# A change to a kernel

A Trainium2 kernel in raw Bass. Each change is traced through the code before it is run; then its result is given, and at the end why.

## The inputs

The reference program's inputs, by name, type and shape:

~~~text
x: float32 [16, 128, 512]
ctx_1024: float32 [16, 2048, 512]
L0_xattn_Wq: float32 [512, 512]
L0_xattn_bq: float32 [512]
L0_xattn_Wk: float32 [512, 32]
L0_xattn_bk: float32 [32]
L0_xattn_Wv: float32 [512, 32]
L0_xattn_bv: float32 [32]
L0_xattn_Wo: float32 [512, 512]
L0_xattn_bo: float32 [512]
L0_attn_Ww: float32 [512, 512]
L0_attn_Wr: float32 [512, 512]
L0_attn_decay: float32 [4]
L0_attn_log_alpha: float32 [4]
L0_ffn_Wg: float32 [512, 16]
L0_ffn_w1: float32 [16, 512, 2048]
L0_ffn_w2: float32 [16, 2048, 512]
~~~

## The kernel

This version passes the check below. Parts that the changes do not touch are left out, as marked.

~~~python
from contextlib import ExitStack
import numpy as np
import concourse.bass as bass
from concourse import mybir
F32, F32R, U32 = mybir.dt.float32, mybir.dt.float32r, mybir.dt.uint32
ALU, ACT, AX = mybir.AluOpType, mybir.ActivationFunctionType, mybir.AxisListType
P = 128
B, S, D = 16, 2048, 512
NH, HD = 16, 32
DC = D // P
KB = S // P
HG = NH // 4
DH = 4
CH = 64
E, F = 16, 2048
FT = F // P
CAP = (B * P + E - 1) // E
ROWS = E * CAP
EPS = 1e-5
# ... lines 20 to 25 stand in the diff
        self.sem, self.per, self.n = sem, None, 0
class Stage:
    def __init__(self, name, lanes, events, clock=0.0):
        self.name, self.lanes, self.events, self.t, self.steps = name, lanes, events, clock, []
    def at(self, t):
        assert t >= self.t - 1e-9, (self.name, self.t, t)
        self.t = t
    def step(self, eng, fn, name=None, after=(), lane=None, by=1):
        if lane is None:
            lane = self.lanes[(self.name, eng)]
        if name is not None:
            lane.n += by
            assert name not in self.events, name
            self.events[name] = (lane, lane.n)
        self.steps.append((self.t, eng, fn, name is not None and (lane, by), tuple(after)))
    def dma(self, eng, fn, name, lane, after=()):
        self.step(eng, fn, name, after, lane, 16)
def issue(e, eng, parts, events, bases=None):
    merged = sorted(((s[0], n, j, s, b) for n, (st, b) in enumerate(parts)
                     for j, s in enumerate(st.steps)), key=lambda m: m[:3])
    for _, _, _, (_, on, fn, mark, after), b in merged:
        if on != eng:
            continue
        need = {}
        for a in after:
# ... lines 51 to 64 left out
def first_pipeline(nc, T, keep):
    with ExitStack() as ctx:
        def sb(name, shape, dt=F32):
            return ctx.enter_context(nc.sbuf_tensor(name, shape, dt))
        def lane(name):
            return Lane(ctx.enter_context(nc.semaphore(name)))
        bank = [ctx.enter_context(nc.psum_tensor(f"bank{i}", [P, 512], F32)) for i in range(8)]
        A_BANK, B_BANK, PV_BANK, T_BANK, KV_BANK, POST = bank[0:2], bank[2:4], bank[4], bank[5], bank[6], bank[7]
        cst = sb("cst", [P, NCONST, P])
        ident = cst[:, C_IDENT, :]
# ... lines 75 to 105 stand in the diff
        ss, rn = sb("ss", [P, DH]), sb("rn", [P, DH])
        lg, eg, oh, oh2 = (sb(n, [P, E]) for n in ("lg", "eg", "oh", "oh2"))
        before = sb("before", [P, E])
        sc = sb("sc", [P, 12])
        sidx = sb("sidx", [P, 1], U32)
        gidx_all, gate_all = keep
        lanes = {(s, e): lane(f"{s}_{e}") for s in ("prep", "attn", "max", "post") for e in ("pe", "dve", "act", "pool")}
        L_ctx = [lane(f"ctx_in{c}") for c in range(4)]
        L_x, L_xr, L_x2, L_scat = lane("x_in"), lane("xr_in"), lane("x2_out"), lane("scatter_out")
        L_mrow = [lane(f"mrow_dma{g}") for g in range(HG)]
# ... lines 116 to 119 left out
        def scatter(e):
            e.tensor_tensor(pad_pool[:], mhalf[:, 0:1], mhalf[:, 0:1], ALU.mult)
            return e.indirect_dma_start(
                out=T["disp"][:], out_offset=bass.IndirectOffsetOnAxis(ap=sidx[:, 0:1], axis=0), in_=xn3[:],
                in_offset=None)
        def transposes(e, out, src, n=4, m=P):
            for j in range(n):
                i = e.transpose(out[0:m, j * P:(j + 1) * P], src(j), ident)
            return i
        def copy(on, e, out, in_):
            return e.copy(out, in_) if on == "act" else e.tensor_copy(out, in_)
        load = Stage("load", lanes, ev)
        for c in range(4):
            load.at(8.0 * c + 19.5)
            load.dma("sp", lambda e, b, c=c: e.dma_start(cx[c][:], T["ctx"][bass.ds(b, 1)].rearrange(
                "o (p c k) d -> c p (o k) d", c=4, k=4)[c]), f"ctx{c}", L_ctx[c],
                after=[(f"T{4 * c + 3}", 1)])
# ... lines 137 to 143 stand in the diff
            st.step("pool", lambda e, b: e.tensor_tensor(rs1[:, 0:1], mv1[:, 1:2], eps[:, 0:1], ALU.add), "ve1", ["mv1"])
            st.step("pool", lambda e, b: e.tensor_tensor(rs1[:, 1:2], rs1[:, 0:1], mhalf[:, 0:1], ALU.pow), "rs1",
                    ["ve1"])
            st.at(3.5)
            st.step("dve", lambda e, b: e.tensor_scalar(xn[:], xin[:], mv1[:, 0:1], rs1[:, 1:2], ALU.subtract,
# ... lines 149 to 155 stand in the diff
            def q_proj(e, b):
                for c in range(DC):
# ... lines 158 to 164 stand in the diff
            q4, qf4 = q3[:], qf[:].rearrange("p (h d) -> p h d", h=NH)
            qh = q4.bitcast(F32R)
            st.step("dve", lambda e, b: e.tensor_copy(qh[:, :, 0:HD], qf4), "qh0", ["qf", ("qTp3", 1)])
            st.step("act", lambda e, b: e.copy(qh[:, :, HD:2 * HD], qf4), "qh", ["qf", ("qTp3", 1)])
            st.step("dve", lambda e, b: e.tensor_tensor(q4[:, :, 2 * HD:3 * HD], qf4, q4[:, :, 0:HD], ALU.subtract),
                    "ql", ["qh0"])
            for g in range(HG):
                st.at(9.0 + g)
                st.step("pe", lambda e, b, g=g: transposes(e, T_BANK, lambda j: q3[:, 4 * g + j, :], 4, 3 * HD),
                        f"qTp{g}", ["qh", "ql", "xnT" if g == 0 else f"qT{g - 1}"])
                st.at(9.3 + g)
                on = "act" if g % 2 else "dve"
                st.step(on, lambda e, b, g=g, on=on: copy(on, e, qT[q][0:3 * HD, g * 512:(g + 1) * 512], T_BANK[0:3 * HD, :]),
                        f"qT{g}", [f"qTp{g}", (f"B{UNITS - 1}", 2)])
# ... lines 179 to 223 stand in the diff
                use = 17 * g + n
                a = A_BANK[use % 2]
                prev = 17 * g + n - 2
                w = [f"A_free{prev}"] if prev >= 0 else [(f"A_free{prev + 17 * HG}", 1)]
                if n < 16:
                    h, c = divmod(n, 4)
                    st.at(t0 + 0.7 * n)
# ... lines 231 to 237 stand in the diff
                else:
                    st.step("dve", lambda e, b: e.tensor_reduce(
                        mneg[:], mpart[g % 2][:].rearrange("p (h c) -> p h c", h=4), AX.X, ALU.max, negate=True),
                        f"mneg{g}", [f"A_free{use - 1}", (f"A{17 * g - 1}", 0) if g else (f"A{17 * HG - 1}", 1)])
                    st.at(t0 + 0.7 * n + 0.8)
                    st.step("pe", lambda e, b, a=a: e.transpose(a[0:4, 0:P], mneg[:], ident), f"A{use}",
                            w + [f"mneg{g}"])
                    st.at(t0 + 0.7 * n + 1.0)
                    st.step("act", lambda e, b, a=a: e.copy(mrow[g % 2][:], a[0:4, 0:P]), f"A_free{use}",
                            [f"A{use}", (f"mrow{g - 2}", 0) if g > 1 else (f"mrow{g + 2}", 1)])
                    st.dma("sp", lambda e, b: e.dma_start(
                        qT[q][3 * HD:3 * HD + 1, g * 512:(g + 1) * 512].bitcast(F32).rearrange(
                            "o (h t) -> o h t", h=4), mrow[g % 2][:].bitcast(F32)), f"mrow{g}", L_mrow[g], after=[f"A_free{use}"])
        def attn_steps(st, q):
            mine = []
            for g in range(HG):
                for k in range(KB):
                    u = g * KB + k
                    def scores(st=st, g=g, k=k, u=u):
                        w = [f"exp{u - 2}"] if u > 1 else [(f"exp{u - 2 + UNITS}", 1)]
                        if k == 0:
                            w += [f"mrow{g}"]
                        st.step("pe", lambda e, b: e.matmul(
                            B_BANK[u % 2][:], kT[q][0:3 * HD + 1, k * P:(k + 1) * P],
# ... lines 262 to 291 stand in the diff
        def heads(ap, n=DH):
            return ap.rearrange("p (h t) -> p h t", h=n)
        def post_steps(st, q):
            hop = [2.2]
            def pe(fn, name, after=()):
                st.at(hop[0])
                st.step("pe", fn, name, list(after))
                hop[0] += 0.45
            def then(eng, fn, name, after=()):
                st.at(max(st.t, hop[0]))
                st.step(eng, fn, name, list(after))
            def gap(n=0.85):
                hop[0] = max(hop[0], st.t) + n
            def norm(src, dst, stt, mv, rs, tag, dep, war):
                then("dve", lambda e, b: e.bn_stats(stt[:], src[:]), "st" + tag, [dep])
                then("dve", lambda e, b: aggregate(e, mv[:], stt[:]), "mv" + tag, ["st" + tag])
                then("pool", lambda e, b: e.tensor_tensor(rs[:, 0:1], mv[:, 1:2], eps[:, 0:1], ALU.add), "ve" + tag,
# ... lines 309 to 312 left out
                then("dve", lambda e, b: e.tensor_scalar(dst[:], src[:], mv[:, 0:1], rs[:, 1:2], ALU.subtract,
                                                         ALU.mult), "xn" + tag, ["mv" + tag, "rs" + tag] + war)
                gap(0.6)
            def project(name, lhs, w, after):
                def f(e, b):
                    for c in range(DC):
                        i = e.matmul(POST[:], lhs[:, c * P:(c + 1) * P], w[:, c, :], start=c == 0, stop=c == DC - 1)
                    return i
                pe(f, name, after)
            def per_head(name, lhs, rhs, after):
                def f(e, b):
                    for h in range(DH):
                        i = e.matmul(POST[:, h * P:(h + 1) * P], lhs(h), rhs(h), start=True, stop=True)
                    return i
                pe(f, name, after)
            def cut(t):
# ... lines 329 to 335 stand in the diff
            then("act", lambda e, b: e.copy(oT1[:], POST[:]), "oT1", ["oT1p"])
            gap()
            project("x1p", oT1, wo, ["oT1"])
            then("dve", lambda e, b: e.tensor_tensor(x1[:], POST[:], xr[:], ALU.add), "x1", ["x1p", "xb"])
            norm(x1, xn2, st2, mv2, rs2, "2", "x1", [])
            then("pool", lambda e, b: e.tensor_tensor(x12[:], x1[:], xn2[:], ALU.add), "x12", ["xn2"])
            pe(lambda e, b: transposes(e, POST, cut(xn2)), "xn2Tp", ["xn2"])
            then("act", lambda e, b: e.copy(xn2T[:], POST[:]), "xn2T", ["xn2Tp"])
            then("dve", lambda e, b: e.tensor_tensor(rk[:], xn2[:], xn2[:], ALU.mult), "sq", ["xn2"])
            then("dve", lambda e, b: e.tensor_reduce(ss[:], heads(rk[:]), AX.X, ALU.add), "ss", ["sq"])
# ... lines 346 to 348 left out
            then("dve", lambda e, b: e.tensor_tensor(heads(rk[:]), heads(xn2[:]),
                                                     rn[:].unsqueeze(2).to_broadcast([P, DH, P]), ALU.mult),
                 "rk", ["rn", "ss"])
            gap(0.3)
            project("Vp", xn2T, ww, ["xn2T"])
            then("act", lambda e, b: e.copy(V[:], POST[:]), "V", ["Vp"])
            gap()
            pe(lambda e, b: transposes(e, POST, cut(rk)), "rkTp", ["rk", "V"])
            then("act", lambda e, b: e.copy(rkT[:, :, 1:P + 1], heads(POST[:])), "rkT", ["rkTp"])
# ... lines 358 to 368 stand in the diff
            gap(1.4)
            per_head("Ip", lambda h: rkT[:, h, 0:P], lambda h: rkT[:, h, 1:P + 1], ["XT1a"])
            then("dve", lambda e, b: e.tensor_tensor(IT[:], POST[:], decI[:].rearrange("p h t -> p (h t)"),
                                                     ALU.mult), "IT", ["Ip"])
            gap()
            xs, xts, last = "X1", "XT1", "IT"
            for lv in range(6):
                s = 2 << lv
                per_head(f"Yp{s}", cut(MT), cut(X), ["MT", xs, last])
                then("dve", lambda e, b, lv=lv: e.tensor_tensor(
                    heads(Y[:]), heads(POST[:]), cst[:, C_LEVEL + lv, :].unsqueeze(1).to_broadcast([P, DH, P]),
                    ALU.mult), f"Y{s}", [f"Yp{s}"])
                gap()
                if s < CH:
                    per_head(f"Zp{s}", cut(XT), cut(Y), [f"Y{s}", xts])
                    then("dve", lambda e, b: e.tensor_tensor(X[:], X[:], POST[:], ALU.subtract), f"X{s}",
                         [f"Zp{s}"])
                    gap()
                per_head(f"ZTp{s}", cut(Y), cut(XT), [f"Y{s}", xts] + ([f"X{s}"] if s < CH else []))
                then("dve", lambda e, b: e.tensor_tensor(XT[:], XT[:], POST[:], ALU.subtract), f"XT{s}",
                     [f"ZTp{s}"])
                gap()
                xs, xts, last = f"X{s}", f"XT{s}", f"XT{s}"
            per_head("Vnp", cut(XT), cut(V), ["XT64"])
            then("act", lambda e, b: e.copy(Vn[:], POST[:]), "Vn", ["Vnp"])
            gap()
            per_head("oT2p", cut(Vn), cut(IT), ["Vn"])
            then("act", lambda e, b: e.copy(oT2[:], POST[:]), "oT2", ["oT2p"])
            gap()
            project("x2p", oT2, wr, ["oT2"])
            then("dve", lambda e, b: e.tensor_tensor(x2[:], POST[:], x12[:], ALU.add), "x2",
                 ["x2p", "x12", ("x2out", 1)])
            st.dma("sp", lambda e, b: e.dma_start(T["x2"][bass.ds(b, 1)].rearrange("o p d -> p (o d)"), x2[:]),
                   "x2out", L_x2, after=["x2"])
            norm(x2, xn3, st3, mv3, rs3, "3", "x2", [("scat", 1)])
            pe(lambda e, b: transposes(e, POST, cut(xn3)), "xn3Tp", ["xn3"])
            then("act", lambda e, b: e.copy(xn3T[:], POST[:]), "xn3T", ["xn3Tp"])
            gap()
            def logits(e, b):
                for c in range(DC):
                    i = e.matmul(POST[:, 0:E], xn3T[:, c * P:(c + 1) * P], wg[:, c, :], start=c == 0,
                                 stop=c == DC - 1)
                return i
            pe(logits, "lgp", ["xn3T"])
            then("dve", lambda e, b: e.tensor_copy(lg[:], POST[:, 0:E]), "lg0", ["lgp"])
            then("dve", lambda e, b: e.tensor_reduce(sc[:, 0:1], lg[:], AX.X, ALU.max, negate=True), "lmax",
                 ["lg0", ("eg", 1)])
            then("act", lambda e, b: e.activation(eg[:], lg[:], ACT.Exp, bias=sc[:, 0:1],
                                                  accum_out=sc[:, 1:2]), "eg", ["lmax", ("gate", 1)])
            then("dve", lambda e, b: e.tensor_reduce(sc[:, 2:3], eg[:], AX.X, ALU.max), "emax", ["eg"])
            then("dve", lambda e, b: e.scalar_tensor_tensor(oh2[:], eg[:], sc[:, 2:3], iota[:], ALU.is_ge, ALU.mult),
                 "cand", ["emax"])
            then("dve", lambda e, b: e.tensor_reduce(sc[:, 3:4], oh2[:], AX.X, ALU.min), "best", ["cand"])
# ... lines 422 to 424 left out
            def places(e, b):
                e.matmul(POST[:, 0:E], cst[:, C_UPPER, :], oh[:], start=True, stop=False)
                return e.matmul(POST[:, 0:E], cst[:, C_ONES, :], before[:], start=False, stop=True)
            pe(places, "locp", ["oh", "lg0", ("before", 1)])
            then("dve", lambda e, b: e.tensor_tensor(oh2[:], POST[:, 0:E], oh[:], ALU.mult), "lg", ["locp"])
            then("dve", lambda e, b: e.tensor_tensor(before[:], before[:], oh[:], ALU.add), "before", ["locp"])
            then("dve", lambda e, b: e.tensor_reduce(sc[:, 4:5], oh2[:], AX.X, ALU.add), "loc", ["lg"])
# ... lines 432 to 435 left out
            then("dve", lambda e, b: e.tensor_scalar(sc[:, 7:8], sc[:, 3:4], float(CAP), float(E * CAP), ALU.mult,
                                                     ALU.add), "row0", ["best"])
            then("dve", lambda e, b: e.tensor_tensor(sc[:, 8:9], sc[:, 7:8], sc[:, 6:7], ALU.add), "row",
                 ["row0", "locc"])
            then("dve", lambda e, b: e.tensor_tensor(sc[:, 9:10], sc[:, 8:9], cst[:, C_DUMP, 0:1], ALU.subtract),
                 "d0", ["row"])
            then("dve", lambda e, b: e.scalar_tensor_tensor(sc[:, 10:11], sc[:, 9:10], sc[:, 5:6],
                                                            cst[:, C_DUMP, 0:1], ALU.mult, ALU.add), "d1",
# ... lines 444 to 446 left out
            then("dve", lambda e, b: e.reciprocal(sc[:, 11:12], sc[:, 1:2]), "ginv", ["eg"])
            then("dve", lambda e, b: e.tensor_tensor(gate_all[:, bass.ds(b, 1)], sc[:, 11:12], sc[:, 5:6],
                                                     ALU.mult), "gate", ["ginv", "valid"])
            st.dma("pool", lambda e, b: scatter(e), "scat", L_scat, after=["sidx", "xn3"])
        pre, att_st, post = {}, {}, {}
        all_lanes = list(lanes.values()) + L_ctx + [L_x, L_xr, L_x2, L_scat] + L_mrow
        for q in (0, 1):
# ... lines 454 to 463 left out
            for g in range(1, HG):
# ... lines 465 to 470 left out
        def parts(i, known):
            out = []
            for off, sts in ((2, lambda q: [load]), (1, lambda q: [pre[q]]), (0, lambda q: att_st[q]),
                             (-1, lambda q: [post[q]])):
                if known is not None:
                    b = known + off
                    if not 0 <= b < B:
                        continue
                    out += [(s, b) for s in sts(b % 2)]
                else:
                    reg, d = i
                    out += [(s, (reg, d + off)) for s in sts((d + off) % 2)]
            return out
        s_w, s_c, s_setup, s_zero = (ctx.enter_context(nc.semaphore(n)) for n in
# ... lines 485 to 491 stand in the diff
            with e.Fori(2, B - 3, 2) as r:
                bases = {}
                for d in (0, 1):
                    issue(e, eng, parts((r, d), None), ev, bases)
            for i in (B - 2, B - 1, B):
# ... lines 497 to 499 left out
        def _(e):
            e.dma_start(cst[:], T["consts"]).then_inc(s_c, 16)
            for dst, src in ((iota[:], T["iota"]), (decay[:], T["decay"]), (lalpha[:], T["log_alpha"])):
                e.dma_start(dst, src).then_inc(s_c, 16)
            for dst, src in ((wq, "Wq"), (wkv[:, :, 0:HD], "Wk"), (wkv[:, :, HD:2 * HD], "Wv"), (wo, "Wo"),
                             (ww, "WwT"), (wr, "WrT"), (wg, "Wg")):
                e.dma_start(dst[:] if src not in ("Wk", "Wv") else dst,
# ... lines 507 to 514 stand in the diff
            run(e, "sp")
            for l in all_lanes:
                if l.per:
                    e.wait_ge(l.sem, B * l.per)
        @block.gpsimd
        def _(e):
            e.memset(xn3[:], 0.0).then_inc(s_sp, 1)
            e.memset(mhalf[:], -0.5).then_inc(s_sp, 1)
# ... lines 523 to 531 stand in the diff
            e.wait_ge(s_setup, SETUP)
            run(e, "pool")
        @block.scalar
        def _(e):
            e.wait_ge(s_c, 64)
            e.activation(logg[:], decay[:], ACT.Exp, scale=-1.0).then_inc(s_sa, 1)
            e.activation(alpha[:], lalpha[:], ACT.Exp).then_inc(s_sa, 1)
# ... lines 539 to 541 left out
            e.activation(gamma[:], logg[:], ACT.Exp).then_inc(s_sa, 1)
            for n, (dst, which) in enumerate(((decT, C_EXPO), (decI, C_EXPO_I))):
                for h in range(DH):
                    e.activation(dst[:, h, :], cst[:, which, :], ACT.Exp, scale=logg[:, h:h + 1]).then_inc(s_sa, 1)
            e.wait_ge(s_setup, SETUP)
            e.wait_ge(s_w, 16 * N_W)
            run(e, "act")
        @block.vector
        def _(e):
            n = [0]
            def own(ins):
                n[0] += 1
                ins.then_inc(s_setup, 1)
                e.wait_ge(s_setup, n[0])
            e.wait_ge(s_sa, 2)
            own(e.tensor_scalar(logg[:], logg[:], 1.0, None, ALU.add))
            own(e.reciprocal(logg[:], logg[:]))
            e.wait_ge(s_sa, 4 + 2 * DH)
            for h in range(DH):
# ... lines 561 to 581 stand in the diff
        def sb(name, shape, dt=F32):
            return ctx.enter_context(nc.sbuf_tensor(name, shape, dt))
        def lane(name):
            return Lane(ctx.enter_context(nc.semaphore(name)))
        bank = [ctx.enter_context(nc.psum_tensor(f"ebank{i}", [P, 512], F32)) for i in range(8)]
        T_BANK, H_BANK, Y_BANK = bank[0], bank[1:5], bank[5:7]
        w1 = [sb(f"w1{i}", [P, DC, F]) for i in range(2)]
        w2 = [sb(f"w2{i}", [P, FT, D]) for i in range(2)]
        dis = [sb(f"dis{i}", [P, D]) for i in range(2)]
        dT = [sb(f"dT{i}", [P, DC, P]) for i in range(2)]
        hT = [sb(f"hT{i}", [P, 4 * P]) for i in range(4)]
        eo = [sb(f"eo{i}", [P, D]) for i in range(2)]
        ident = sb("eident", [P, P])
# ... lines 595 to 600 left out
        for q in (0, 1):
# ... lines 602 to 607 left out
            H = F // 2
            ld.at(0.0)
            ld.dma("sp", lambda e, b, q=q: e.dma_start(dis[q][:], T["disp"].rearrange("(n p) d -> n p d", p=P)[
                bass.ds(b, 1)].rearrange("o p d -> p (o d)")), f"rows{q}", L_d[q], after=[("dTp", 2)])
            for j in range(2):
                ld.at(1.0 + j)
                ld.dma("sp", lambda e, b, q=q, j=j: e.dma_start(
                    w1[q][:, :, j * H:(j + 1) * H], T["w1"][bass.ds(b, 1)].rearrange(
                        "o (c p) f -> p (o c) f", p=P)[:, :, j * H:(j + 1) * H]), f"w1{q}{j}", L_w1[q][j],
                    after=[(f"H{2 * j + 1}", 2)])
            for j in range(2):
                ld.at(3.0 + j)
                ld.dma("sp", lambda e, b, q=q, j=j: e.dma_start(
                    w2[q][:, 8 * j:8 * j + 8, :], T["w2"][bass.ds(b, 1)].rearrange(
                        "o (h c p) m -> h p (o c) m", p=P, h=2)[j]), f"w2{q}{j}", L_w2[q][j],
                    after=[(f"Y{2 * j + 1}", 2)])
            def turn(e, b, q=q):
                for c in range(DC):
                    i = e.transpose(T_BANK[:, c * P:(c + 1) * P], dis[q][:, c * P:(c + 1) * P], ident[:])
                return i
            cp.at(0.0)
            cp.step("pe", turn, "dTp", [f"rows{q}", ("dT", 1)])
            cp.step("dve", lambda e, b, q=q: e.tensor_copy(dT[q][:].rearrange("p c t -> p (c t)"), T_BANK[:]), "dT",
                    ["dTp", ("H3", 2)])
            def up(e, b, g, q):
                for f in range(4):
                    for c in range(DC):
                        i = e.matmul(H_BANK[g][:, f * P:(f + 1) * P],
                                     w1[q][:, c, (4 * g + f) * P:(4 * g + f + 1) * P], dT[q][:, c, :],
                                     start=c == 0, stop=c == DC - 1)
# ... lines 638 to 643 left out
            for g in range(4):
                cp.at(1.0 + g)
                cp.step("pe", lambda e, b, g=g, q=q: up(e, b, g, q), f"H{g}",
                        [f"w1{q}{g // 2}", "dT", (f"relu{g}", 1)])
                if g % 2:
                    cp.step("act", lambda e, b, g=g: e.activation(hT[g][:], H_BANK[g][:], ACT.Relu), f"relu{g}",
                            [f"H{g}", (f"Y{g}", 1)])
                else:
                    cp.step("dve", lambda e, b, g=g: e.tensor_scalar(hT[g][:], H_BANK[g][:], 0.0, None, ALU.max),
                            f"relu{g}", [f"H{g}", (f"Y{g}", 1)])
# ... lines 654 to 688 left out
        def _(e):
            e.dma_start(ident[:], T["consts"][:, C_IDENT, :]).then_inc(s_id, 16)
# ... lines 691 to 704 left out
def last_part(nc, T, keep):
    N = 4
    with ExitStack() as ctx:
        gidx_all, gate_all = keep
        rows = [ctx.enter_context(nc.sbuf_tensor(f"rows{i}", [P, D], F32)) for i in range(N)]
        res = [ctx.enter_context(nc.sbuf_tensor(f"res{i}", [P, D], F32)) for i in range(N)]
        index = ctx.enter_context(nc.sbuf_tensor("index", [P, B], U32))
# ... lines 712 to 716 left out
        def _(e):
            e.wait_ge(s_index, 1)
            for b in range(B):
                if b >= N:
                    e.wait_ge(s_sum, b - N + 1)
                e.indirect_dma_start(out=rows[b % N][:], out_offset=None, in_=T["eo"][:],
# ... lines 723 to 725 left out
        def _(e):
            for b in range(B + N - 1):
                if b < B:
                    if b >= N:
                        e.wait_ge(s_out[b % N], 16 * (b // N))
                    e.dma_start(res[b % N][:], T["x2"][b]).then_inc(s_res[b % N], 16)
                if b >= N - 1:
                    o = b - N + 1
                    e.wait_ge(s_sum, o + 1)
                    e.dma_start(T["out"][o], res[o % N][:]).then_inc(s_out[o % N], 16)
            for i in range(N):
                e.wait_ge(s_out[i], 16 * (B // N))
        @block.vector
        def _(e):
            e.tensor_copy(index[:], gidx_all[:]).then_inc(s_index, 1)
            for b in range(B):
                e.wait_ge(s_rows[b % N], 16 * (b // N + 1))
                e.wait_ge(s_res[b % N], 16 * (b // N + 1))
                e.scalar_tensor_tensor(res[b % N][:], rows[b % N][:], gate_all[:, b:b + 1], res[b % N][:],
                                       ALU.mult, ALU.add).then_inc(s_sum, 1)
def program(nc, T):
    with ExitStack() as ctx:
        keep = [ctx.enter_context(nc.sbuf_tensor(n, [P, B], F32)) for n in ("gidx_all", "gate_all")]
        first_pipeline(nc, T, keep)
        nc.all_engine_barrier()
        second_pipeline(nc, T)
        nc.all_engine_barrier()
        last_part(nc, T, keep)
def tables():
# ... lines 755 to 757 left out
    same = r // CH == q // CH
# ... lines 759 to 762 left out
    c[:, C_PAIR_T] = -1.0 * ((q % 2 == 1) & (r == q - 1))
# ... lines 764 to 769 left out
def kernel(**inputs):
    from concourse import bacc
    from concourse.bass_utils import run_bass_kernel_spmd
    nc = bacc.Bacc("TRN2", target_bir_lowering=False, num_devices=1)
    g = {k: np.asarray(v) for k, v in inputs.items()}
    def rows(v):
        return np.ascontiguousarray(np.broadcast_to(v[None, :], (P, v.shape[0])))
# ... lines 777 to 783 stand in the diff
        "iota": rows(np.arange(E, dtype=np.float32) - E),
    }
    T = {k: nc.dram_tensor(f"in_{k}", v.shape, F32, kind="ExternalInput").ap() for k, v in arrays.items()}
    T["out"] = nc.dram_tensor("out", (B, P, D), F32, kind="ExternalOutput").ap()
    T["x2"] = nc.dram_tensor("x2_scratch", (B, P, D), F32, kind="Internal").ap()
    T["disp"] = nc.dram_tensor("dispatched", (ROWS + P, D), F32, kind="Internal").ap()
    T["eo"] = nc.dram_tensor("expert_rows", (ROWS, D), F32, kind="Internal").ap()
    program(nc, T)
    r = run_bass_kernel_spmd(nc, [{f"in_{k}": v for k, v in arrays.items()}], core_ids=[0])
    return r.results[0]["out"]
~~~

## The check

Each version is built for the chip and then run in the instruction-level simulator with its race detector on. The run must end, and the outputs must be finite and agree with the reference within bounds. A version can fail by a data race, a semaphore race, a deadlock, NaN or inf, wrong values, a read of memory that it has not written, or a refusal by the build. The simulator fills memory that was never written with NaN and refuses most reads of bytes that still belong to an earlier tile. The race detector takes semaphore waits and drains, with what follows from them, as order. Queue order serves between TensorE's matmuls and transposes, except in the row-tile case below; on another engine it does not order a compute instruction's write after an earlier compute instruction's read, whatever the distance. It also counts as data races, when nothing orders them, two engines on one PSUM bank and 32-partition quadrant, reads included; two matmuls from different row tiles of one tiling mode into one bank and quadrant; and two Pool instructions in which different Q7 cores both read or both write the same 16 partitions, the cores being counted from each operand's start partition. A wait on an engine's compute instruction covers its earlier compute instructions. Most reads of SBUF or PSUM bytes last written under another tensor's name are refused, padding included.

## Change 1, to the kernel above

~~~diff
--- before.py
+++ after.py
@@ -20,6 +20,8 @@
 SCALE = float(HD) ** -0.5
 C_IDENT, C_EXPO, C_EXPO_I, C_UPPER, C_PAIR, C_PAIR_T, C_ONES, C_DUMP, C_LEVEL = range(9)
 NCONST = C_LEVEL + 6
+NF, NHI, NL = 2, 4, 3
+LAG = 2.4
 UNITS = HG * KB
 class Lane:
     def __init__(self, sem):
@@ -75,31 +77,37 @@
         iota = sb("iota", [P, E])
         wq, wo, ww, wr = (sb(n, [P, DC, D]) for n in ("wq", "wo", "ww", "wr"))
         wkv = sb("wkv", [P, DC, 2 * HD])
+        wkv2 = sb("wkv2", [P, DC, 4 * HD], F32R)
         wg = sb("wg", [P, DC, E])
-        bq, bo, bkv = sb("bq", [P, D]), sb("bo", [P, D]), sb("bkv", [P, 2 * HD])
+        bq, bo, bkv = sb("bq", [P, D]), sb("bo", [P, D]), sb("bkv", [2 * HD, 1])
         decay, lalpha = sb("decay", [P, DH]), sb("lalpha", [P, DH])
         logg, alpha, gamma = sb("logg", [P, DH]), sb("alpha", [P, DH]), sb("gamma", [P, DH])
-        decT, decI, dec1, dec1T = (sb(n, [P, DH, P]) for n in ("decT", "decI", "dec1", "dec1T"))
+        decT, decI, dec1 = (sb(n, [P, DH, P]) for n in ("decT", "decI", "dec1"))
         mhalf, eps = sb("mhalf", [P, DH]), sb("eps", [P, 1])
         pad_dve, pad_pool = sb("pad_dve", [P, 1]), sb("pad_pool", [P, 1])
         cx = [sb(f"cx{c}", [P, 4, D]) for c in range(4)]
-        cxT = [sb(f"cxT{i}", [P, DC, P]) for i in range(2)]
-        kv = [sb(f"kv{i}", [P, KB, 2 * HD + 1]) for i in range(2)]
-        k3 = [sb(f"k3{i}", [P, 4, 3 * HD]) for i in range(2)]
+        cxh, cxl = sb("cxh", [P, DC, 512], F32R), sb("cxl", [P, DC, 512], F32R)
+        kvlow, kvs = sb("kvlow", [2 * HD, 512]), sb("kvs", [P, 512])
+        v3 = [sb(f"v3{i}", [P, KB, 2 * HD + 1], F32R) for i in range(2)]
         kT = [sb(f"kT{i}", [P, S], F32R) for i in range(2)]
         qT = [sb(f"qT{i}", [P, NH * P], F32R) for i in range(2)]
-        xin, xn, xnT, qf = sb("xin", [P, D]), sb("xn", [P, D]), sb("xnT", [P, DC, P]), sb("qf", [P, D])
+        xin, xnT, qf = sb("xin", [P, D]), sb("xnT", [P, DC, P]), sb("qf", [P, D])
+        xn = xin
         q3 = sb("q3", [P, NH, 3 * HD])
         st1, mv1, rs1 = sb("st1", [P, 6]), sb("mv1", [P, 2]), sb("rs1", [P, 2])
-        pr = [sb(f"pr{i}", [P, 512]) for i in range(3)]
+        pf = [sb(f"pf{i}", [P, 512]) for i in range(NF)]
+        ph = [sb(f"ph{i}", [P, 512], F32R) for i in range(NHI)]
+        pl = [sb(f"pl{i}", [P, 512], F32R) for i in range(NL)]
+        oS, oN, oSum = sb("oS", [2 * HD + 1, 512]), sb("oN", [P, 4, 2 * HD + 1]), sb("oSum", [P, 4, HD])
         mpart = [sb(f"mpart{i}", [P, 16]) for i in range(2)]
         mneg = sb("mneg", [P, 4])
         mrow = [sb(f"mrow{i}", [4, P], F32R) for i in range(2)]
         rsum = sb("rsum", [P, 4])
         att = [sb(f"att{i}", [P, D]) for i in range(2)]
-        (xr, oT1, x1, xn2, x12, rk, xn2T, V, MT, IT, X, XT, Y, Vn, oT2, x2, xn3, xn3T) = (
-            sb(n, [P, D]) for n in ("xr", "oT1", "x1", "xn2", "x12", "rk", "xn2T", "V", "MT", "IT", "X", "XT",
-                                    "Y", "Vn", "oT2", "x2", "xn3", "xn3T"))
+        xr, x1, xn2, x12, rk, V, Y, x2, xn3, turned = (
+            sb(n, [P, D]) for n in ("xr", "x1", "xn2", "x12", "rk", "V", "Y", "x2", "xn3", "turned"))
+        XT, MT, X, IT, Vn = xr, x1, xn2, rk, Y
+        oT1 = xn2T = oT2 = xn3T = turned
         rkT = sb("rkT", [P, DH, P + 1])
         st2, mv2, rs2 = sb("st2", [P, 6]), sb("mv2", [P, 2]), sb("rs2", [P, 2])
         st3, mv3, rs3 = sb("st3", [P, 6]), sb("mv3", [P, 2]), sb("rs3", [P, 2])
@@ -137,7 +145,7 @@
         def prep_steps(st, q):
             st.at(0.0)
             st.dma("sp", lambda e, b: e.dma_start(xin[:], T["x"][bass.ds(b, 1)].rearrange("o p d -> p (o d)")),
-                   "x", L_x, after=[("xn", 1)])
+                   "x", L_x, after=[("xnTp", 1)])
             st.at(2.0)
             st.step("dve", lambda e, b: e.bn_stats(st1[:], xin[:]), "st1", ["x"])
             st.step("dve", lambda e, b: aggregate(e, mv1[:], st1[:]), "mv1", ["st1"])
@@ -149,7 +157,7 @@
                                                         ALU.mult), "xn", ["mv1", "rs1", ("xnTp", 1)])
             st.at(4.5)
             st.step("pe", lambda e, b: transposes(e, T_BANK, lambda j: xn[:, j * P:(j + 1) * P]), "xnTp",
-                    ["xn", ("kTc3", 1)])
+                    ["xn", ("vl3", 1)])
             st.at(5.0)
             st.step("act", lambda e, b: e.copy(xnT[:].rearrange("p c t -> p (c t)"), T_BANK[:]), "xnT",
                     ["xnTp"])
@@ -158,7 +166,7 @@
                     i = e.matmul(KV_BANK[:], xnT[:, c, :], wq[:, c, :], start=c == 0, stop=c == DC - 1)
                 return i
             st.at(6.5)
-            st.step("pe", q_proj, "Qp", ["xnT", ("kv3", 1)])
+            st.step("pe", q_proj, "Qp", ["xnT", ("kvs3", 1)])
             st.at(7.0)
             st.step("dve", lambda e, b: e.scalar_tensor_tensor(qf[:], KV_BANK[:], SCALE, bq[:], ALU.mult, ALU.add),
                     "qf", ["Qp", ("qh", 1)])
@@ -179,45 +187,51 @@
             for k in range(KB):
                 t = 13.0 + 2.0 * k
                 c, kk = divmod(k, 4)
+                cols = slice(kk * P, (kk + 1) * P)
+                bank3 = T_BANK[:].rearrange("p (c t) -> p c t", c=DC)
                 st.at(t)
-                prev = "qT3" if k == 0 else (f"kTc{k // 4 - 1}" if k % 4 == 0 and k else f"cxT{k - 1}")
+                prev = "qT3" if k == 0 else (f"vl{c - 1}" if kk == 0 else f"cxl{k - 1}")
                 st.step("pe", lambda e, b, c=c, kk=kk: transposes(
                     e, T_BANK, lambda j: cx[c][:, kk, j * P:(j + 1) * P]), f"T{k}", [f"ctx{c}", prev])
                 st.at(t + 0.2)
-                on = "act" if k % 2 else "dve"
-                st.step(on, lambda e, b, k=k, on=on: copy(
-                    on, e, cxT[k % 2][:].rearrange("p c t -> p (c t)"), T_BANK[:]), f"cxT{k}",
-                    [f"T{k}"] + ([f"KVp{k - 2}"] if k > 1 else [(f"KVp{KB - 2 + k}", 1)]))
-                def kv_proj(e, b, k=k, kk=kk):
-                    o = KV_BANK[:, 64 * kk:64 * kk + 64]
+                st.step("act", lambda e, b, cols=cols, bank3=bank3: e.copy(cxh[:, :, cols], bank3), f"cxh{k}",
+                        [f"T{k}"] + ([f"KVp{c - 1}" if c else ("KVp3", 1)] if kk == 0 else []))
+                st.step("dve", lambda e, b, cols=cols, bank3=bank3: e.tensor_tensor(
+                    cxl[:, :, cols], bank3, cxh[:, :, cols].bitcast(F32), ALU.subtract), f"cxl{k}", [f"cxh{k}"])
+                if kk < 3:
+                    continue
+                def kv_proj(e, b):
                     for j in range(DC):
-                        i = e.matmul(o, cxT[k % 2][:, j, :], wkv[:, j, :], start=j == 0, stop=j == DC - 1)
+                        e.matmul(KV_BANK[:], wkv2[:, j, :], cxh[:, j, :], start=j == 0, stop=False)
+                        i = e.matmul(KV_BANK[:], wkv2[:, j, :], cxl[:, j, :], start=False, stop=j == DC - 1)
                     return i
-                st.at(t + 1.2)
-                st.step("pe", kv_proj, f"KVp{k}", [f"cxT{k}"] + (
-                    (["qf"] if k == 0 else [f"kv{c - 1}"]) if kk == 0 else []))
-                if kk == 3:
-                    r = slice(4 * c, 4 * c + 4)
-                    ph = c % 2
-                    st.step("dve", lambda e, b, r=r: e.tensor_tensor(
-                        kv[q][:, r, 0:2 * HD], KV_BANK[:, 0:256].rearrange("p (k n) -> p k n", k=4),
-                        bkv[:].unsqueeze(1).to_broadcast([P, 4, 2 * HD]), ALU.add), f"kv{c}",
-                        [f"KVp{k}", (f"PV{UNITS - 1}", 2)])
-                    kr = k3[ph][:].bitcast(F32R)
-                    w = [f"kTp{c - 2}"] if c > 1 else [(f"kTp{c + 2}", 1)]
-                    st.step("act", lambda e, b, r=r, kr=kr: e.copy(kr[:, :, 0:HD], kv[q][:, r, 0:HD]),
-                            f"kh0{c}", [f"kv{c}"] + w)
-                    st.step("dve", lambda e, b, r=r, kr=kr: e.tensor_copy(kr[:, :, 2 * HD:3 * HD], kv[q][:, r, 0:HD]),
-                            f"kh1{c}", [f"kv{c}"] + w)
-                    st.step("pool", lambda e, b, r=r, ph=ph: e.tensor_tensor(
-                        k3[ph][:, :, HD:2 * HD], kv[q][:, r, 0:HD], k3[ph][:, :, 0:HD], ALU.subtract),
-                        f"kl{c}", [f"kh0{c}"])
-                    st.at(t + 1.8)
-                    st.step("pe", lambda e, b, ph=ph: transposes(e, T_BANK, lambda j: k3[ph][:, j, :], 4, 3 * HD),
-                            f"kTp{c}", [f"kh1{c}", f"kl{c}", f"cxT{k}"])
-                    st.step("dve", lambda e, b, c=c: e.tensor_copy(kT[q][0:3 * HD, c * 512:(c + 1) * 512],
-                                                                   T_BANK[0:3 * HD, :]), f"kTc{c}",
-                            [f"kTp{c}", (f"B{UNITS - 1}", 2)])
+                st.at(t + 1.0)
+                st.step("pe", kv_proj, f"KVp{c}", [f"cxl{k}", f"kvs{c - 1}" if c else "qf"])
+                st.at(t + 1.3)
+                st.step("act", lambda e, b: e.copy(kvlow[:], KV_BANK[2 * HD:4 * HD, :]), f"kvlow{c}",
+                        [f"KVp{c}", f"kvs{c - 1}" if c else ("kvs3", 1)])
+                st.step("dve", lambda e, b: e.scalar_tensor_tensor(
+                    kvs[0:2 * HD, :], KV_BANK[0:2 * HD, :], bkv[:, 0:1], kvlow[:], ALU.add, ALU.add), f"kvs{c}",
+                    [f"kvlow{c}", f"vTp{c - 1}" if c else ("vTp3", 1), f"kl{c - 1}" if c else ("kl3", 1),
+                     f"kh{c - 1}" if c else ("kh3", 1)])
+                ks = slice(c * 512, (c + 1) * 512)
+                st.step("act", lambda e, b, ks=ks: e.copy(kT[q][0:HD, ks], kvs[0:HD, :]), f"kh{c}",
+                        [f"kvs{c}", (f"B{UNITS - 1}", 2)])
+                st.step("dve", lambda e, b, ks=ks: e.tensor_copy(kT[q][2 * HD:3 * HD, ks], kvs[0:HD, :]),
+                        f"kh2{c}", [f"kvs{c}", (f"B{UNITS - 1}", 2)])
+                st.step("dve", lambda e, b, ks=ks: e.tensor_tensor(
+                    kT[q][HD:2 * HD, ks], kvs[0:HD, :], kT[q][0:HD, ks].bitcast(F32), ALU.subtract),
+                    f"kl{c}", [f"kh{c}"])
+                vb = T_BANK[:].rearrange("p (k n) -> p k n", k=4)[:, :, HD:2 * HD]
+                vk = slice(4 * c, 4 * c + 4)
+                st.at(t + 1.9)
+                st.step("pe", lambda e, b: transposes(e, T_BANK, lambda j: kvs[:, j * P:(j + 1) * P]), f"vTp{c}",
+                        [f"kvs{c}", f"cxl{k}"])
+                st.step("act", lambda e, b, vb=vb, vk=vk: e.copy(v3[q][:, vk, 0:HD], vb), f"vh{c}",
+                        [f"vTp{c}", (f"PV{UNITS - 1}", 2)])
+                st.step("dve", lambda e, b, vb=vb, vk=vk: e.tensor_tensor(
+                    v3[q][:, vk, HD:2 * HD], vb, v3[q][:, vk, 0:HD].bitcast(F32), ALU.subtract), f"vl{c}",
+                    [f"vh{c}"])
             maxima(st, 0, q, 47.5)
         def maxima(st, g, q, t0):
             for n in range(17):
@@ -231,7 +245,7 @@
                     st.step("pe", lambda e, b, h=h, c=c, a=a: e.matmul(
                         a[:], qT[q][0:3 * HD, (4 * g + h) * P:(4 * g + h + 1) * P],
                         kT[q][0:3 * HD, c * 512:(c + 1) * 512], start=True, stop=True), f"A{use}",
-                        w + ([f"qT{g}", "kTc3", "qT3"] if n == 0 else []))
+                        w + ([f"qT{g}", "kh3", "kh23", "kl3", "qT3"] if n == 0 else []))
                     st.at(t0 + 0.7 * n + 0.3)
                     st.step("dve", lambda e, b, n=n, a=a: e.tensor_reduce(mpart[g % 2][:, n:n + 1], a[:], AX.X,
                                                                           ALU.max), f"A_free{use}", [f"A{use}"])
@@ -262,30 +276,49 @@
                             qT[q][0:3 * HD + 1, g * 512:(g + 1) * 512], start=True, stop=True), f"B{u}", w)
                     mine.append((u, scores))
                     def expo(st=st, g=g, k=k, u=u):
-                        st.step("act", lambda e, b: e.activation(pr[u % 3][:], B_BANK[u % 2][:], ACT.Exp),
-                                f"exp{u}", [f"B{u}", f"PV{u - 3}" if u > 2 else (f"PV{u - 3 + UNITS}", 1)])
+                        def free(by, n):
+                            return f"{by}{u - n}" if u >= n else (f"{by}{u - n + UNITS}", 1)
+                        st.step("act", lambda e, b: e.activation(ph[u % NHI][:], B_BANK[u % 2][:], ACT.Exp),
+                                f"exph{u}", [f"B{u}", free("PV", NHI)])
+                        st.step("act", lambda e, b: e.activation(pf[u % NF][:], B_BANK[u % 2][:], ACT.Exp),
+                                f"exp{u}", [f"B{u}", free("pl", NF)])
+                        st.step("pool", lambda e, b: e.tensor_tensor(
+                            pl[u % NL][:], pf[u % NF][:], ph[u % NHI][:].bitcast(F32), ALU.subtract),
+                            f"pl{u}", [f"exp{u}", free("PV", NL)])
                     mine.append((u + 0.1, expo))
                     def weigh(st=st, g=g, k=k, u=u):
                         def f(e, b):
-                            for j in range(4):
-                                i = e.matmul(PV_BANK[:, 33 * j:33 * j + 33], pr[u % 3][:, j * P:(j + 1) * P],
-                                             kv[q][:, k, HD:2 * HD + 1], start=k == 0 and j == 0,
-                                             stop=k == KB - 1, skip_group_check=True)
-                            return i
-                        w = [f"exp{u}"]
+                            e.matmul(PV_BANK[0:2 * HD + 1, :], v3[q][:, k, :], ph[u % NHI][:], start=k == 0,
+                                     stop=False)
+                            return e.matmul(PV_BANK[0:2 * HD + 1, :], v3[q][:, k, :], pl[u % NL][:],
+                                            start=False, stop=k == KB - 1)
+                        w = [f"pl{u}"]
                         if k == 0:
-                            w += [f"att{g - 1}" if g else (f"att{HG - 1}", 1), "kv3"]
+                            w += [f"oN{g - 1}" if g else (f"oN{HG - 1}", 1), "vl3"]
                         st.step("pe", f, f"PV{u}", w)
-                    mine.append((u + 1.2, weigh))
+                    mine.append((u + LAG + (0.7 if k == 0 else 0.2 if k == 1 else 0), weigh))
+                def turn(st=st, g=g):
+                    st.step("act", lambda e, b: e.copy(oS[:], PV_BANK[0:2 * HD + 1, :]), f"oS{g}",
+                            [f"PV{g * KB + KB - 1}", f"oTp{g - 1}" if g else (f"oTp{HG - 1}", 1)])
+                def turn2(st=st, g=g):
+                    def f(e, b):
+                        for j in range(4):
+                            i = e.transpose(PV_BANK[:, 65 * j:65 * j + 65], oS[:, j * P:(j + 1) * P],
+                                            ident[0:2 * HD + 1, 0:2 * HD + 1])
+                        return i
+                    st.step("pe", f, f"oTp{g}", [f"oS{g}"])
                 def normalise(st=st, g=g):
-                    o = PV_BANK[:, 0:132].rearrange("p (h n) -> p h n", h=4)
-                    st.step("dve", lambda e, b: e.reciprocal(rsum[:], o[:, :, HD]), f"rsum{g}",
-                            [f"PV{g * KB + KB - 1}"])
+                    st.step("dve", lambda e, b: e.tensor_copy(oN[:].rearrange("p h n -> p (h n)"),
+                                                              PV_BANK[:, 0:4 * 65]), f"oN{g}", [f"oTp{g}"])
+                    st.step("dve", lambda e, b: e.reciprocal(rsum[:], oN[:, :, 2 * HD]), f"rsum{g}", [f"oN{g}"])
+                    st.step("dve", lambda e, b: e.tensor_tensor(oSum[:], oN[:, :, 0:HD], oN[:, :, HD:2 * HD],
+                                                                ALU.add), f"oSum{g}", [f"oN{g}"])
                     st.step("dve", lambda e, b: e.tensor_tensor(
-                        att[q][:, g * P:(g + 1) * P].rearrange("p (h n) -> p h n", h=4), o[:, :, 0:HD],
+                        att[q][:, g * P:(g + 1) * P].rearrange("p (h n) -> p h n", h=4), oSum[:],
                         rsum[:].unsqueeze(2).to_broadcast([P, 4, HD]), ALU.mult), f"att{g}",
-                        [f"rsum{g}", ("oT1p", 2)])
-                mine.append((g * KB + KB + 0.6, normalise))
+                        [f"rsum{g}", f"oSum{g}", ("oT1p", 2)])
+                end = g * KB + KB - 1 + LAG
+                mine += [(end + 0.1, turn), (end + 0.9, turn2), (end + 1.0, normalise)]
             for t, f in sorted(mine, key=lambda m: m[0]):
                 st.at(t)
                 f()
@@ -329,7 +362,7 @@
                 return lambda h: t[:, h * P:(h + 1) * P]
             st.at(0.0)
             st.dma("sp", lambda e, b: e.dma_start(xr[:], T["x"][bass.ds(b, 1)].rearrange("o p d -> p (o d)")),
-                   "xr", L_xr, after=[("x1", 1)])
+                   "xr", L_xr, after=[("Vnp", 1)])
             st.at(2.0)
             st.step("pool", lambda e, b: e.tensor_tensor(xr[:], xr[:], bo[:], ALU.add), "xb", ["xr"])
             pe(lambda e, b: transposes(e, POST, cut(att[q])), "oT1p", ["att3", ("lg", 1)])
@@ -358,11 +391,12 @@
             gap()
             per_head("Gp", lambda h: rkT[:, h, 0:P], lambda h: rkT[:, h, 0:P], ["rkT"])
             then("dve", lambda e, b: e.tensor_tensor(MT[:], POST[:], decT[:].rearrange("p h t -> p (h t)"),
-                                                     ALU.mult), "MT", ["Gp"])
+                                                     ALU.mult), "MT", ["Gp", "x12"])
             then("dve", lambda e, b: e.tensor_tensor(X[:], POST[:], dec1[:].rearrange("p h t -> p (h t)"),
                                                      ALU.mult), "X1a", ["Gp"])
-            then("dve", lambda e, b: e.tensor_tensor(XT[:], POST[:], dec1T[:].rearrange("p h t -> p (h t)"),
-                                                     ALU.mult), "XT1a", ["Gp"])
+            then("dve", lambda e, b: e.tensor_tensor(
+                heads(XT[:]), heads(MT[:]), cst[:, C_PAIR_T, :].unsqueeze(1).to_broadcast([P, DH, P]), ALU.mult),
+                "XT1a", ["MT"])
             idb = ident.unsqueeze(1).to_broadcast([P, DH, P])
             then("pool", lambda e, b: e.tensor_tensor(heads(X[:]), heads(X[:]), idb, ALU.add), "X1", ["X1a"])
             then("pool", lambda e, b: e.tensor_tensor(heads(XT[:]), heads(XT[:]), idb, ALU.add), "XT1", ["XT1a"])
@@ -485,7 +519,7 @@
                                      ("w_in", "const_in", "setup_dve", "zero_out"))
         s_sp = ctx.enter_context(nc.semaphore("setup_pool"))
         s_sa = ctx.enter_context(nc.semaphore("setup_act"))
-        N_W, SETUP = 11, 2 + 4 * DH + 3
+        N_W, SETUP = 11, 2 + 3 * DH + 8
         def run(e, eng):
             for i in (-2, -1, 0, 1):
                 issue(e, eng, parts(None, i), ev)
@@ -507,8 +541,8 @@
                             T[src].rearrange("(c p) n -> p c n", p=P)).then_inc(s_w, 16)
             e.dma_start(bq[:], T["bq"]).then_inc(s_w, 16)
             e.dma_start(bo[:], T["bo"]).then_inc(s_w, 16)
-            e.dma_start(bkv[:, 0:HD], T["bk"]).then_inc(s_w, 16)
-            e.dma_start(bkv[:, HD:2 * HD], T["bv"]).then_inc(s_w, 16)
+            e.dma_start(bkv[0:HD, :], T["bk"]).then_inc(s_w, 16)
+            e.dma_start(bkv[HD:2 * HD, :], T["bv"]).then_inc(s_w, 16)
             e.wait_ge(s_sp, 1)
             e.dma_start(T["disp"].rearrange("(n p) d -> p n d", p=P),
                         xn3[:].unsqueeze(1).to_broadcast([P, ROWS // P + 1, D])).then_inc(s_zero, 16)
@@ -523,9 +557,7 @@
             e.memset(eps[:], EPS).then_inc(s_sp, 1)
             e.memset(before[:], 0.0).then_inc(s_sp, 1)
             e.memset(rkT[:, :, 0:1], 0.0).then_inc(s_sp, 1)
-            for q in (0, 1):
-                e.memset(kv[q][:, :, 2 * HD:2 * HD + 1], 1.0).then_inc(s_sp, 1)
-            e.wait_ge(s_sp, 7)
+            e.wait_ge(s_sp, 5)
             e.wait_ge(s_w, 16 * N_W)
             e.wait_ge(s_c, 64)
             e.wait_ge(s_zero, 16)
@@ -561,21 +593,25 @@
                 own(e.tensor_tensor(decT[:, h, :], decT[:, h, :], cst[:, C_UPPER, :], ALU.mult))
                 own(e.scalar_tensor_tensor(decI[:, h, :], decI[:, h, :], alpha[:, h:h + 1], cst[:, C_UPPER, :],
                                            ALU.mult, ALU.mult))
-                own(e.tensor_tensor(dec1T[:, h, :], decT[:, h, :], cst[:, C_PAIR_T, :], ALU.mult))
             for h in range(DH):
                 own(e.tensor_scalar(dec1[:, h, :], cst[:, C_PAIR, :], gamma[:, h:h + 1], None, ALU.mult))
             e.wait_ge(s_w, 16 * N_W)
+            own(e.tensor_copy(wkv2[:, :, 0:2 * HD], wkv[:]))
+            own(e.tensor_tensor(wkv2[:, :, 2 * HD:4 * HD], wkv[:], wkv2[:, :, 0:2 * HD].bitcast(F32), ALU.subtract))
+            for q in (0, 1):
+                own(e.memset(v3[q][:, :, 2 * HD:2 * HD + 1].bitcast(F32), 1.0))
+            own(e.memset(kvs[2 * HD:P, :], 0.0))
             for q in (0, 1):
                 own(e.memset(kT[q][3 * HD:3 * HD + 1, :].bitcast(F32), 1.0))
             own(e.tensor_scalar(bq[:], bq[:], SCALE, None, ALU.mult))
             assert n[0] == SETUP
-            e.wait_ge(s_sp, 7)
+            e.wait_ge(s_sp, 5)
             run(e, "dve")
         @block.tensor
         def _(e):
             e.wait_ge(s_setup, SETUP)
             e.wait_ge(s_w, 16 * N_W)
-            e.wait_ge(s_sp, 7)
+            e.wait_ge(s_sp, 5)
             run(e, "pe")
 def second_pipeline(nc, T):
     with ExitStack() as ctx:
@@ -777,7 +813,7 @@
     arrays = {
         "x": g["x"], "ctx": g["ctx_1024"], "Wq": g["L0_xattn_Wq"], "Wk": g["L0_xattn_Wk"],
         "Wv": g["L0_xattn_Wv"], "Wo": g["L0_xattn_Wo"], "bq": rows(g["L0_xattn_bq"]),
-        "bk": rows(g["L0_xattn_bk"]), "bv": rows(g["L0_xattn_bv"]), "bo": rows(g["L0_xattn_bo"]),
+        "bk": g["L0_xattn_bk"].reshape(HD, 1), "bv": g["L0_xattn_bv"].reshape(HD, 1), "bo": rows(g["L0_xattn_bo"]),
         "WwT": np.ascontiguousarray(g["L0_attn_Ww"].T), "WrT": np.ascontiguousarray(g["L0_attn_Wr"].T),
         "decay": rows(g["L0_attn_decay"]), "log_alpha": rows(g["L0_attn_log_alpha"]), "Wg": g["L0_ffn_Wg"],
         "w1": g["L0_ffn_w1"], "w2": g["L0_ffn_w2"], "consts": tables(),
~~~

### Trace

**Step 1. The diff, in order.**
- Constants `NF, NHI, NL = 2, 4, 3` and `LAG = 2.4`.
- Buffers: `wkv2`, `cxh`, `cxl`, `kvlow`, `kvs`, `v3`, `pf`/`ph`/`pl`, `oS`/`oN`/`oSum` arrive; `dec1T`, `cxT`, `kv`, `k3`, `pr` go. Aliases: `xn = xin`, `XT, MT, X, IT, Vn = xr, x1, xn2, rk, Y`, four names on `turned`.
- Prep: waits of `x`, `xnTp`, `Qp`; the KV loop is rewritten on T_BANK and KV_BANK.
- Maxima: new waits on `kT`.
- Attention: exp twice, residue on Pool, transposed PV_BANK, transpose back.
- Post: `xr`, `MT`, `XT1a`.
- Setup: SETUP, `s_sp` 7 to 5, `bkv` as a column; host `bk`, `bv`.

**Step 2. Space.** In bytes per partition: cst 7168, iota 64, four weights 32768, wkv 1024, wkv2 2048, wg 256, biases 4100, decay group 80, dec tables 6144, small 28: 53680. cx 32768, cxh and cxl 16384, kvlow and kvs 4096, v3 8320, kT 16384, qT 16384: 148016. xin, xnT, qf 6144, q3 6144, statistics 40, pf/ph/pl 18432, oS/oN/oSum 3600: 182376. mpart to att 5280, ten rows 20480, rkT 2064, the remainder with keep 612: 210812. The Trainium skill gives 224 KiB less 16 KiB, about 208 KiB. It leaves about 2,000; rounding the small tensors to 32 bytes would cost about 520. It fits, though tightly.

**Step 3. Setup counts.** `own` runs 2 times, then 2 per head (8), 4 for `dec1`, 2 for `wkv2`, 2 for `v3`, 1 for `kvs`, 2 for `kT`, 1 for `bq`: 22. SETUP is 2 + 12 + 8 = 22. Pool memsets: xn3, mhalf, eps, before, rkT, so 5. DMAs: seven weights and four biases, N_W 11. `wkv2` is made after `e.wait_ge(s_w, 16 * N_W)`. The counts agree.

**Step 4. KV projection.** Columns of `wkv2` are K hi, V hi, K lo, V lo, so KV_BANK holds hi products on partitions 0-63 and lo products on 64-127, 512 tokens wide, one bank. `kvlow` copies 64:128 to 0:64; `kvs` adds one PSUM input, one SBUF input and a `[64,1]` scalar. Legal. Token order: `cols` puts tile kk at kk*128, which is the old `kT` order.

**Step 5. Prep hazards, c = 0, 1, 3.** T0 waits `qT3`; T1 waits `cxl0`; T4 waits `vl0`. `cxl` waits `cxh`, so ScalarE and VectorE never meet on T_BANK. `cxh4` waits KVp0; `cxl4` follows it. `KVp1` waits `kvs0`, which waited `kvlow0`. `kvs1` waits `vTp0`, `kl0`, `kh0`; `kh20` is earlier than `kl0` on VectorE and is covered. `vTp0` waits `cxl3`. Next batch: `xnTp` waits `("vl3", 1)`, `Qp` waits `("kvs3", 1)`. Could the transpose of all 128 partitions of `kvs` read unwritten rows? `own(e.memset(kvs[2 * HD:P, :], 0.0))` answers that.

**Step 6. kT and v3.** `kT` rows are kh, kl, kh against q3's qh, qh, ql, as before. `kl` reads `kvs` and `kT` both from partition 0 and writes from 32. Names `kh0..kh3` and `kh20..kh23` do not collide. A waits `kh3`, `kh23`, `kl3`. Overwrites wait `("B63", 2)`, or through `kh`; `v3` waits `("PV63", 2)`. Column 64 is memset to 1.0.

**Step 7. Exp, residue, PV.** `exph{u}` waits PV{u-4}: ph has 4 slots. `exp{u}` waits pl{u-2}: pf has 2. `pl{u}` waits PV{u-3}: 3 slots. But 64 % 3 = 1: does unit 0 of the next batch, slot 0, meet unit 63, also slot 0, while it waits only for PV61? `pl0` waits `exp0`, which waits B0, which stands on the TensorE queue after the previous batch's PV63, as iterations are issued one after another. MATMULs complete in program order by the Trainium skill, so PV63 has read the slot. Units 1 and 2 are covered likewise. `B{u}` waits `exp{u-2}`, the second of the two readers of the bank.

**Step 8. PV_BANK turn.** Output `[65,512]`, start at k = 0, stop at k = 15: one group. `oS` waits PV15; `oTp` waits `oS`; `oN` waits `oTp`; the next group's PV waits `oN`. In `oTp`, `oS[:, 128 columns]` with a 65x65 identity gives `[128,65]`, four at 65*j up to 260. Ones give the sum in column 64; hi and lo are added in `oSum`.
Question: `rsum` is rewritten while `att{g-1}` may still read it, now that PV no longer waits `att`? `rsum{g}` waits `oN{g}`, a VectorE instruction after `att{g-1}`; that wait covers it, and `oSum{g}` too. `oN{g}` itself comes after `att{g-1}` has waited for `rsum` and `oSum`.

**Step 9. Deadlock.** Group 0 ends at 17.4, turn at 17.5, transposes 18.3, normalise 18.4, next PV at 19.1. `exph19` waits PV15; `pl19` waits PV16, which needs `pl16` and `oN0`, neither behind it on Pool. `B{u}` needs at most PV{u-6}. `xr` waits `Vnp` of an earlier iteration. No cycle appears.

**Step 10. Aliases in post.** `MT` over x1: readers st2, xn2, x12, and `MT` waits `x12`. `X1a` over xn2: rk via rkTp to Gp, x12 by the wait queued before `MT`. `XT1a` over xr: the reader x1 precedes `MT`, which is waited for. `Ip` waits `XT1a`, which covers `X1a`'s read of POST. `IT` over rk: rkTp is before Ip on TensorE. `Vn` over Y: ZTp64 is before Vnp. `turned`: each writer waits a transpose or matmul queued after the last reader. `xr` reload waits `("Vnp", 1)`, the last reader of XT. `xn` in place: `mv1` waited for `st1`, and the next load waits `xnTp`. `MT * C_PAIR_T` equals POST times the old `dec1T`.

**Step 11. Operand rules left.** F32R with 65 stationary columns and a Pool write in F32R: the Trainium skill does not say that either is refused; this stays a residual doubt. Every F32R matmul operand is written as F32R, except constants exact at 1.0, which `kT` also takes through a bitcast.

**Step 12. Weighing.** No fault was found. Riskiest is the reuse of `pl` across a batch with 64 % 3 = 1, closed by `exp0` waiting B0 behind PV63. The tight space and the 65-column F32R operand remain as doubts. The forecast is a pass.

Verdict before the run: it passes the check (chance of passing: 77 in 100).

### Result

The version passed the check.

## Why change 1 passed

A near version failed with a data race:

~~~text
RaceCondition: Serialization hazard (Pool instruction with Q7 core 2 writing SBUF partitions 32-47 then Pool instruction with Q7 core 0 writing SBUF partitions 32-47): the earlier instruction is Pool instruction #39 and engine Pool is only synchronized with Pool instructions through #37 when the current instruction issues; two Q7 cores both reading, or both writing, the same 16 SBUF partitions at the same time can corrupt data and hang the Pool engine (seen on trn2 hardware). Make the Pool engine wait for the earlier instruction's completion before it issues the current one.
Earlier instruction:
[cut]
~~~

From that version to this one:

~~~diff
--- before.py
+++ after.py
@@ -220,5 +220,5 @@
                 st.step("dve", lambda e, b, ks=ks: e.tensor_copy(kT[q][2 * HD:3 * HD, ks], kvs[0:HD, :]),
                         f"kh2{c}", [f"kvs{c}", (f"B{UNITS - 1}", 2)])
-                st.step("pool", lambda e, b, ks=ks: e.tensor_tensor(
+                st.step("dve", lambda e, b, ks=ks: e.tensor_tensor(
                     kT[q][HD:2 * HD, ks], kvs[0:HD, :], kT[q][0:HD, ks].bitcast(F32), ALU.subtract),
                     f"kl{c}", [f"kh{c}"])
~~~

The easiest break is the K residue `kl`, which reads `kvs[0:HD, :]` from partition 0 and writes `kT[q][HD:2 * HD, ks]` from partition 32. The passing version issues it as `st.step("dve", ...)`; the near version used `"pool"`, and that engine name is the only line that differs.

The settled rule counts Q7 cores from the operand's start partition. On Pool, an output starting at 32 gives partitions 32-47 to core 0, while an output starting at partition 0 gives them to core 2. The message reports exactly this pair, core 2 then core 0, both writing 32-47, with Pool synchronized only through #37 while the earlier instruction is #39. The two writes need not share bytes. The later instruction is therefore `kl`; the earlier is likely a full-height `pl` step, whose output `pl[u % NL][:]` starts at 0, though the message names neither step. `kl` waits only for `kh{c}`, which orders it at most after older `pl` steps that ScalarE has already waited for, not after one just issued on Pool.

With `kl` on VectorE, the printed Pool compute outputs start at partition 0, so a core always meets its own 16 partitions. The data dependency through `kh{c}` stays intact. The rule comes from the message and the check; the Trainium skill also warns that consecutive Pool instructions are no barrier between cores.

The trace in hindsight. The forecast was right, but no step tested Pool's core-to-partition mapping. Step 6 came nearest: it saw `kl` read from partition 0 and write from 32, yet did not close the risk by its engine, `"dve"`. Step 12 ranked the reuse of `pl` riskiest; its argument through B0 and PV63 holds.

Step 11 is false: "Every F32R matmul operand is written as F32R, except constants exact at 1.0". Row `3 * HD` of `qT` is also written as F32, by the `mrow` DMA with `.bitcast(F32)`; its data were first written to `mrow` as F32R. Step 9's "`B{u}` needs at most PV{u-6}" is also off at a group's turn: `B20` waits for `exp18`, which stands behind `oS0` on the ScalarE queue, and `oS0` waits for `PV15`, which is PV{u-5}; `PV15` is earlier on TensorE, so no cycle follows.

The byte total 210812, the remainder of about 2,000 and SETUP 22 recount correctly. The pass settles the build's acceptance of that space, the 65-column F32R operand and Pool's F32R write. The chip was not run.

To carry over. When a change gives Pool an output that starts at a partition other than 0, count its Q7 cores from that start and compare them with every neighbouring Pool instruction no wait orders, even where the bytes differ.
